# A change to a kernel

A Trainium2 kernel in Tile for eight cores. Each change is traced through the code before it is run; then its result is given, and at the end why.

## The inputs

From the reference program:

~~~python
kernel_name = 'mk_flamingo_gated_d1_seqx_r4_0f1a32'
~~~

The reference program's inputs, by name, type and shape, before any split over the cores:

~~~text
x: bfloat16 [2, 1024, 256]
ctx_1024: bfloat16 [2, 77, 256]
g_xattn: bfloat16 [1]
g_ffn: bfloat16 [1]
L0_xattn_Wq: bfloat16 [256, 256]
L0_xattn_bq: bfloat16 [256]
L0_xattn_Wk: bfloat16 [256, 256]
L0_xattn_bk: bfloat16 [256]
L0_xattn_Wv: bfloat16 [256, 256]
L0_xattn_bv: bfloat16 [256]
L0_xattn_Wo: bfloat16 [256, 256]
L0_xattn_bo: bfloat16 [256]
L0_ffn_w_gate: bfloat16 [704, 256]
L0_ffn_w_up: bfloat16 [704, 256]
L0_ffn_w_down: bfloat16 [256, 704]
~~~

## The kernel

This version passes the check below.

~~~python
import math
from contextlib import ExitStack
import concourse.bass as bass
import concourse.tile as tile
from concourse import mybir
F32 = mybir.dt.float32
BF = mybir.dt.bfloat16
F16 = mybir.dt.float16
U16 = mybir.dt.uint16
A = mybir.AluOpType
AF = mybir.ActivationFunctionType
AX = mybir.AxisListType
ET = mybir.EngineType
GROUPS = [list(range(8))]
RND = 1.5 * 2.0**32
QS = 2.0**14
def input_shard_spec():
    return {
        "x": ("core_a", ("core_b", "hbm"), None),
        "ctx_1024": ("core_a", None, None),
        "L0_ffn_w_gate": (("core_a", "core_b", "hbm"), None),
        "L0_ffn_w_up": (("core_a", "core_b", "hbm"), None),
        "L0_ffn_w_down": (("core_a", "core_b", "hbm"), None),
    }
def kernel(tc, ins, outs):
    nc = tc.nc
    v, s, g, t, sy = nc.vector, nc.scalar, nc.gpsimd, nc.tensor, nc.sync
    x = ins["x"][:, :, :].rearrange("o (t p) d -> p (o t) d", p=128)
    out = outs[0][:, :, :].flatten().rearrange("(r t p d) -> t p r d", t=2, p=128, d=256)
    lowp = nc.allow_low_precision(reason="bf16 quantization scales")
    GH = [list(range(0, 6)), list(range(6, 12)), list(range(12, 16))]
    GB = [0, 96, 160]
    with (
        tc.tile_pool(name="sb", bufs=1) as P,
        tc.tile_pool(name="w2", bufs=4) as P2,
        tc.tile_pool(name="ps", bufs=1, space=bass.MemoryType.PSUM) as PS,
        lowp,
    ):
        def mm(o, l, r, start=True, stop=True, **kw):
            t.matmul(o, lhsT=l, rhs=r, start=start, stop=stop, **kw)
        def mmx(o, l, r, start=False):
            mm(o, l, r, start=start, stop=True, skip_group_check=True)
        def T(shape, dt, name):
            return PS.tile(shape, dt, name=name, tag="T", bufs=1)
        def M(shape, dt, name):
            return PS.tile(shape, dt, name=name, tag="M", bufs=2)
        def X(shape, dt, name):
            return PS.tile(shape, dt, name=name, tag="X1", bufs=1)
        def B(shape, dt, name):
            return psb[0].tile(shape, dt, name=name, tag="S", bufs=psb[1])
        psb_stack = ExitStack()
        psb = [psb_stack.enter_context(tc.tile_pool(name="psb", bufs=1, space=bass.MemoryType.PSUM)), 2]
        def split_banks():
            psb_stack.close()
            psb[:] = [psb_stack.enter_context(tc.tile_pool(name="psg", bufs=1, space=bass.MemoryType.PSUM)), 4]
        s.preload_act_table_set("natural_log_exp_and_others")
        stack = ExitStack()
        stack.enter_context(tc.manual_schedule(engines={ET.DVE, ET.Activation, ET.PE, ET.SP, ET.Pool}))
        def wload(eng, nm):
            w = P.tile([128, 2, 256], BF, name=nm)
            eng.dma_start(w[:], ins["L0_xattn_" + nm][:, :].rearrange("(k p) d -> p k d", p=128))
            return w
        rows = P.tile([128, 3, 256], BF, name="rows")
        def bload(eng, i, nm):
            eng.dma_start(rows[:, i, :], ins["L0_xattn_" + nm][:].unsqueeze(0).broadcast_to([128, 256]))
        xs = P.tile([128, 2, 256], BF, name="xs")
        ctx = P.tile([128, 256], BF, name="ctx")
        wgu = P.tile([128, 2, 256], BF, name="wgu")
        wd = P.tile([128, 176], BF, name="wd")
        wo = P.tile([128, 3, 256], BF, name="wo")
        woc = P.tile([128, 3, 256], BF, name="woc")
        wom = P.tile([128, 3], F32, name="wom")
        xc = P.tile([128, 2, 256], BF, name="xc")
        gl = P.tile([128, 2], BF, name="gl")
        sy.dma_start(xs[:], x)
        s.dma_start(ctx[:77, :], ins["ctx_1024"][:, :, :].rearrange("o p d -> p (o d)"))
        wk = wload(sy, "Wk")
        bload(sy, 0, "bk")
        wq = wload(sy, "Wq")
        bload(sy, 1, "bq")
        sy.dma_start(wgu[:88, 0, :], ins["L0_ffn_w_gate"][:, :])
        sy.dma_start(wgu[:88, 1, :], ins["L0_ffn_w_up"][:, :])
        wv = wload(sy, "Wv")
        for e in range(2):
            for c in range(2):
                p = 64 * e + 32 * c
                sy.dma_start(wd[p : p + 32, :], ins["L0_ffn_w_down"][:, 352 * c + 176 * e : 352 * c + 176 * e + 176])
        sy.dma_start(wo[:, :2], ins["L0_xattn_Wo"][:, :].rearrange("(k p) d -> p k d", p=128))
        c128 = P.tile([128, 128], BF, name="c128")
        v.memset(c128[:], 1.0 / 128)
        kT = P.tile([128, 3, 77], BF, name="kT")
        v.memset(kT[96:128], 1.0)
        vaug = P.tile([128, 16, 17], BF, name="vaug")
        v.memset(vaug[:, :, 16:17], 1.0)
        neg = P.tile([128, 2], F32, name="neg")
        v.memset(neg[:], -1.0)
        lnk = P.tile([128, 1], F32, name="lnk")
        v.memset(lnk[:], math.log(1e-12 * QS))
        eps = P.tile([128, 1], F32, name="eps")
        v.memset(eps[:], 1e-5)
        kfl = 1e-12 * QS
        half = P.tile([128, 2], F32, name="half")
        v.memset(half[:, 0:1], -0.5)
        v.memset(half[:, 1:2], 0.5)
        ident = P.tile([128, 128], BF, name="ident")
        g.memset(ident[:], 0.0)
        g.affine_select(out=ident[:], in_=ident[:], compare_op=A.not_equal, fill=1.0, base=0, pattern=[[-1, 128]], channel_multiplier=1)
        m6 = P.tile([128, 6, 1], BF, name="m6")
        g.memset(m6[:], 1.0)
        g.affine_select(out=m6[:96], in_=m6[:96], compare_op=A.is_ge, fill=0.0, base=0, pattern=[[-16, 6], [0, 1]], channel_multiplier=1)
        g.affine_select(out=m6[:96], in_=m6[:96], compare_op=A.is_ge, fill=0.0, base=15, pattern=[[16, 6], [0, 1]], channel_multiplier=-1)
        g.affine_select(out=m6[96:128], in_=m6[96:128], compare_op=A.is_equal, fill=0.0, base=0, pattern=[[-1, 6], [0, 1]], channel_multiplier=1)
        ident2 = P.tile([128, 64], BF, name="ident2")
        odz = P.tile([128, 16, 2, 11], BF, name="odz")
        mxp = P.tile([128, 6, 128], BF, name="mxp")
        g.memset(mxp[:], 0.0)
        bload(g, 2, "bv")
        g.dma_start(gl[:, 0:1], ins["g_xattn"][:].unsqueeze(0).broadcast_to([128, 1]))
        g.dma_start(wo[:, 2, :], ins["L0_xattn_bo"][:].unsqueeze(0).broadcast_to([128, 256]))
        g.dma_start(gl[:, 1:2], ins["g_ffn"][:].unsqueeze(0).broadcast_to([128, 1]))
        mask = P.tile([128, 6, 77], BF, name="mask")
        s.copy(mask[:], m6[:].broadcast_to([128, 6, 77]))
        def warm(n):
            wm = B([128, 128], F32, "wm")
            for _ in range(n):
                mm(wm[:], c128[:], c128[:])
        def quant(src_red, src_j, np_, n, nb, guard, tag, qcuts=(0, 16), ocuts=None, eng=None, trail=True, fold=None):
            am = P2.tile([128, n, nb], F32, name="am_" + tag)
            v.tensor_reduce(am[:np_], src_red, axis=AX.X, op=A.max, apply_absolute_value=True)
            yield
            sc = P2.tile([128, n, nb], BF, name="sc_" + tag)
            v.tensor_scalar(sc[:np_], am[:np_], QS / 6.0, guard() if callable(guard) else guard, A.mult, A.max)
            yield
            iv = P2.tile([128, n, nb], BF, name="iv_" + tag)
            v.reciprocal(iv[:np_], sc[:np_])
            yield
            q = P2.tile([128, n, 16, nb], F16, name="q_" + tag)
            qi = P2.tile([128, n, 16, nb], F16, name="qi_" + tag)
            o = P2.tile([128, n, 16, nb], BF, name="o_" + tag)
            js, jo = ([slice(a, b) for a, b in zip(c, c[1:])] for c in (qcuts, ocuts or qcuts))
            for j in js:
                (eng or v).tensor_tensor(q[:np_, :, j], src_j[:, :, j], iv[:np_].unsqueeze(2).broadcast_to([np_, n, j.stop - j.start, nb]), A.mult)
                yield
            for j in js:
                v.tensor_scalar(qi[:np_, :, j].bitcast(U16), q[:np_, :, j].bitcast(U16), RND, -RND, A.add, A.add)
            yield
            for j in jo if fold is None else ():
                v.tensor_tensor(o[:np_, :, j], qi[:np_, :, j], sc[:np_].unsqueeze(2).broadcast_to([np_, n, j.stop - j.start, nb]), A.mult)
            for e in range(2) if fold is not None else ():
                r = slice(64 * e, 64 * e + 64)
                g.tensor_tensor(fold[r, :, e], qi[r, 0], sc[r].broadcast_to([64, 16, nb]), A.mult)
            if trail:
                yield
            return o
        evg = P.tile([128, 8, 4, 88], BF, name="evg")
        evd = P.tile([128, 8, 3, 64], BF, name="evd")
        CH = [slice(117 * k, 117 * k + 118) for k in range(3)]
        mg = P.tile([128, 4, 88], BF, name="mg")
        md = P.tile([128, 3, 64], BF, name="md")
        g.memset(md[96:128], 0.0)
        tg = P.tile([128, 2], F32, name="tg")
        def gu_quant():
            og = yield from quant(wgu[:88].rearrange("p u (b j) -> p u b j", j=16), wgu[:88].rearrange("p u (b j) -> p u j b", j=16), 88, 2, 16, 1e-12 * QS, "g", eng=g)
            yield
            pg = M([128, 4, 88], BF, "pg")
            ogf = og[:88].rearrange("p u j b -> p u (j b)")
            for u in range(2):
                for k in range(2):
                    t.transpose(pg[:, 2 * u + k, :], ogf[:, u, k * 128 : k * 128 + 128], ident[:88, :88])
            yield
            v.tensor_copy(mg[:], pg[:])
        def run(gen, n=99):
            for _ in range(n):
                if next(gen, 0) == 0:
                    return
        def both(a, b):
            la = lb = 1
            while la or lb:
                la = la and next(a, 0) != 0
                lb = lb and next(b, 0) != 0
        def both2(a, b, n):
            for _ in range(n):
                run(a, 1)
                run(b, 1)
        gq = gu_quant()
        mv1 = P.tile([128, 2, 2], F32, name="mv1")
        r1 = P.tile([128, 2, 1], F32, name="r1")
        ln1 = P.tile([128, 2, 1], F32, name="ln1")
        xn = P.tile([128, 2, 256], BF, name="xn")
        xnT = P.tile([128, 2, 256], BF, name="xnT")
        kmask = P.tile([128, 16, 77], BF, name="kmask")
        qT = P.tile([128, 3, 256], BF, name="qT")
        def ln1_act(tt):
            s.activation(ln1[:, tt], mv1[:, tt, 1:2], AF.Ln, bias=eps[:], scale=1.0)
            s.activation(r1[:, tt], ln1[:, tt], AF.Exp, scale=-0.5)
        def make_kmask(eng, gi):
            n, h0 = len(GH[gi]), GH[gi][0]
            eng.tensor_tensor(kmask[:, h0 : h0 + n], kT[:, gi, :].unsqueeze(1).broadcast_to([128, n, 77]), mask[:, 6 - n :], A.mult)
        def k_proj(g0, n, pk):
            for i in range(n):
                ms = slice(GB[g0 + i], GB[g0 + i] + 96)
                for k in range(2):
                    mm(pk[:96, i, :77], wk[:, k, ms], ctxT[:, k, :], start=(k == 0), stop=False)
                mm(pk[:96, i, :77], rows[:, 0, ms], c128[:, :77], start=False)
            s.copy(kT[:96, g0 : g0 + n], pk[:96, :n, :77])
        def x_tr(tt):
            px = M([128, 2, 128], BF, "px")
            for k in range(2):
                t.transpose(px[:, k, :], xn[:, tt, k * 128 : k * 128 + 128], ident[:])
            s.copy(xnT[:, :, tt * 128 : tt * 128 + 128], px[:])
        pqs = {}
        def q_evac(tt):
            s.copy(qT[:96, :, tt * 128 : tt * 128 + 128], pqs[tt][:96])
        def q_proj(tt, g0, n, pq, evac=True):
            ts_ = slice(tt * 128, tt * 128 + 128)
            for i in range(n):
                ms = slice(GB[g0 + i], GB[g0 + i] + 96)
                mm(pq[:96, i], rows[:, 1, ms], c128[:], start=True, stop=False)
                for k in range(2):
                    mm(pq[:96, i], wq[:, k, ms], xnT[:, k, ts_], start=False, stop=(k == 1))
            if evac:
                s.copy(qT[:96, g0 : g0 + n, ts_], pq[:96])
            pqs[tt] = pq
        for tt in range(2):
            st = P2.tile([128, 6], F32, name="st")
            v.bn_stats(st[:], xs[:, tt, :])
            v.bn_aggr(mv1[:, tt, :], st[:])
        warm(20)
        pt = M([128, 2, 128], BF, "pt")
        for k in range(2):
            t.transpose(pt[:, k, :77], ctx[:77, k * 128 : k * 128 + 128], ident[:77, :77])
        warm(6)
        ctxT = P.tile([128, 2, 77], BF, name="ctxT")
        s.copy(ctxT[:], pt[:, :, :77])
        for tt in range(2):
            ln1_act(tt)
            v.tensor_scalar(xc[:, tt, :], xs[:, tt, :], mv1[:, tt, 0:1], None, A.subtract)
            v.tensor_scalar(xn[:, tt, :], xs[:, tt, :], mv1[:, tt, 0:1], r1[:, tt, :], A.subtract, A.mult)
        k_proj(2, 1, M([128, 1, 78], F32, "pk"))
        make_kmask(g, 2)
        k_proj(0, 2, B([128, 2, 78], F32, "pk"))
        make_kmask(v, 0)
        make_kmask(g, 1)
        x_tr(0)
        x_tr(1)
        run(gq, 2)
        q_proj(0, 2, 1, T([128, 1, 128], F32, "pq"))
        q_proj(0, 0, 2, B([128, 2, 128], F32, "pq"))
        def d_quant():
            yield from quant(
                wd[:].rearrange("p (o b j) -> p o b j", o=1, j=16),
                wd[:].rearrange("p (o b j) -> p o j b", o=1, j=16), 128, 1, 11, 1e-12 * QS, "d", fold=odz)
            yield
            pd = B([128, 3, 64], F32, "pd")
            odf = odz[:].rearrange("p j e b -> p (j e b)")
            for k, c in enumerate(CH):
                mm(pd[:118, k, :], odf[:, c], ident2[:])
            yield
            s.activation(md[:118], pd[:118], AF.Copy, scale=tg[:118, 1:2])
            g.memset(md[0:1, 1:3], 0.0)
        def gather(dst, src):
            with tc.collective(replica_groups=GROUPS, shared_outs=[dst], sems=1) as cc:
                n = cc.remote_dma_broadcast_einops(dst, src, remote_sem=cc.sems[0], repeat="R p k f -> S p R k f")
                cc.wait_inc(cc.sems[0], n, acquire=[dst])
        c128g = P.tile([128, 128], BF, name="c128g")
        x1s = []
        def tanh_g():
            eg = P.tile([128, 2], F32, name="eg")
            s.activation(eg[:], gl[:], AF.Exp, scale=2.0)
            ei = P.tile([128, 2], F32, name="ei")
            g.tensor_scalar(eg[:], eg[:], 1.0, 1.0, A.add, A.mult)
            g.tensor_tensor(ei[:], eg[:], neg[:], A.pow)
            g.tensor_scalar(tg[:], ei[:], -2.0, 1.0, A.mult, A.add)
            g.tensor_scalar(c128g[:], c128[:], tg[:, 0:1], 1.0, A.mult, A.mult)
        pvs = []
        def v_proj():
            pv = X([128, 256], F32, "pv")
            for k in range(2):
                mm(pv[:77, :], ctxT[:, k, :], wv[:, k, :], start=(k == 0), stop=False)
            yield
            mm(pv[:77, :], c128[:, :77], rows[:, 2, :], start=False)
            pvs.append(pv)
        def v_evac():
            s.copy(vaug[:77, :, :16], pvs[0][:77, :].rearrange("p (h d) -> p h d", h=16))
        def wo_mean(i):
            if i == 1:
                v.tensor_scalar(woc[:, i, :], wo[:, i, :], -1.0 / 256, 0.0, A.mult, A.add, accum_out=wom[:, i : i + 1])
            else:
                s.activation(woc[:, i, :], wo[:, i, :], AF.Copy, scale=-1.0 / 256, accum_out=wom[:, i : i + 1])
        def centre_wo():
            g.tensor_tensor(woc[:], wo[:], wom[:].unsqueeze(2).broadcast_to([128, 3, 256]), A.add)
        cs = {}
        def c_base(tt, pool):
            cs[tt] = pool([128, 256], F32, "c1" if tt else "c0")
            mmx(cs[tt][:], ident[:], xc[:, tt, :], start=True)
            mmx(cs[tt][:], c128g[:], woc[:, 2, :])
        def x1_all():
            x1 = X([128, 2, 256], F32, "x1")
            x1s.append(x1)
            mmx(x1[:], ident[:], xs[:], start=True)
            mmx(x1[:], c128g[:], wo[:, 2:3, :].broadcast_to([128, 2, 256]))
            yield
            for tt in range(2):
                for k in range(2):
                    mmx(x1[:, tt, :], oT[:, k, tt * 128 : tt * 128 + 128], wo[:, k, :])
        sms, pms, exs, avs, obs, rss = {}, {}, {}, {}, {}, {}
        units = [(0, 2), (0, 0), (0, 1), (1, 0), (1, 1), (1, 2)]
        def att_sm(u):
            tt, gi = units[u]
            ts_, n, h0 = slice(tt * 128, tt * 128 + 128), len(GH[gi]), GH[gi][0]
            sms[u] = M([128, n, 77], F32, "sm")
            mm(sms[u][:], qT[:96, gi, ts_], kmask[:96, h0 : h0 + n, :])
        def att_max(u):
            n = len(GH[units[u][1]])
            v.tensor_reduce(mxp[:, u, 102 - n : 102], sms[u][:], axis=AX.X, op=A.max, negate=True)
        def att_pm(u):
            tt, gi = units[u]
            pm = T([128, 128], BF, "pm")
            t.transpose(pm[:], mxp[:, u, :], ident[:])
            pms[u] = pm
        def att_cp(u):
            tt, gi = units[u]
            pm = pms[u]
            (s.copy if u < 3 else v.tensor_copy)(qT[96:128, gi, tt * 128 : tt * 128 + 128], pm[96:128, :])
        def att_ss(u, then_exp=True):
            tt, gi = units[u]
            ts_, n, h0 = slice(tt * 128, tt * 128 + 128), len(GH[gi]), GH[gi][0]
            ss = B([128, 8, 128], F32, "ss")
            for i in range(n):
                mm(ss[:77, i, :], kmask[:, h0 + i, :], qT[:, gi, ts_])
            exs[u] = ss
            if then_exp:
                att_exp(u)
        def att_exp(u):
            n, ss = len(GH[units[u][1]]), exs[u]
            ex = P2.tile([128, 6, 128], BF, name="ex")
            s.activation(ex[:77, :n], ss[:77, :n], AF.Exp, scale=0.25)
            exs[u] = ex
        def att_c(u):
            tt, gi = units[u]
            n, h0 = len(GH[gi]), GH[gi][0]
            if u == 5:
                av, h1 = M([128, n, 17], F32, "av"), 0
                avs[2] = av
            else:
                if u % 3 == 0:
                    avs[tt] = (T if tt else X)([128, 12 if tt else 16, 17], F32, "av")
                av, h1 = avs[tt], h0
            for i in range(n):
                mm(av[:, h1 + i, :], exs[u][:77, i, :], vaug[:77, h0 + i, :])
        oT = P.tile([128, 2, 256], BF, name="oT")
        def o_rs(i):
            n = (16, 12, 4)[i]
            rss[i] = P2.tile([128, n, 1], F32, name=f"rs{i}")
            v.reciprocal(rss[i][:], avs[i][:, :, 16:17])
        def o_ob(i):
            n, h0 = (16, 12, 4)[i], (0, 0, 12)[i]
            if i < 2:
                obs[i] = P2.tile([128, 16, 16], BF, name="ob")
            v.scalar_tensor_tensor(obs[min(i, 1)][:, h0 : h0 + n], avs[i][:, :, :16], tg[:, 0:1], rss[i][:].broadcast_to([128, n, 16]), A.mult, A.mult)
        def att_x(tt):
            ts_ = slice(tt * 128, tt * 128 + 128)
            po = M([128, 2, 128], BF, "po")
            obf = obs[tt][:].rearrange("p h d -> p (h d)")
            for k in range(2):
                t.transpose(po[:, k, :], obf[:, k * 128 : k * 128 + 128], ident[:])
            yield
            v.tensor_copy(oT[:, :, ts_], po[:])
            yield
            for k in range(2):
                mmx(cs[tt][:], oT[:, k, ts_], woc[:, k, :])
        eout = P.tile([128, 2, 8, 256], BF, name="eout")
        rrs, xqTs, hbs, hTs, hts = {}, {}, {}, {}, {}
        junk = P.tile([128, 256], BF, name="junk")
        def var2(tt):
            ssq = P2.tile([128, 1], F32, name="ssq")
            s.activation(junk[:], cs[tt][:], AF.Square, accum_out=ssq[:])
            rr = P2.tile([128, 2], F32, name="rr")
            if tt == 0:
                lv = P2.tile([128, 1], F32, name="lv")
                s.activation(lv[:], ssq[:], AF.Ln, bias=eps[:], scale=1.0 / 256)
                s.activation(rr[:, 1:2], lv[:], AF.Exp, bias=lnk[:], scale=0.5)
                s.activation(rr[:, 0:1], lv[:], AF.Exp, scale=-0.5)
            else:
                w = P2.tile([128, 1], F32, name="w")
                g.tensor_scalar(w[:], ssq[:], kfl * kfl / 256, kfl * kfl * 1e-5, A.mult, A.add)
                g.tensor_tensor(rr[:, 1:2], w[:], half[:, 1:2], A.pow)
                ws.append(w)
            rrs[tt] = rr
        ws = []
        def scale2():
            rr = rrs[1]
            g.tensor_tensor(rr[:, 0:1], ws[0][:], half[:, 0:1], A.pow)
            g.tensor_scalar(rr[:, 0:1], rr[:, 0:1], kfl, 1.0, A.mult, A.mult)
        def x_quant(tt):
            xq = yield from quant(
                cs[tt][:].rearrange("p (o b j) -> p o b j", o=1, j=16),
                cs[tt][:].rearrange("p (o b j) -> p o j b", o=1, j=16), 128, 1, 16, lambda: rrs[tt][:, 1:2], "x", (0, 8, 16))
            yield
            pxqs = []
            xqf = xq[:].rearrange("p o j b -> p (o j b)")
            for k in range(2):
                pxqs.append(M([128, 128], BF, "pxq"))
                t.transpose(pxqs[k][:], xqf[:, k * 128 : k * 128 + 128], ident[:])
            yield
            xqT = P2.tile([128, 2, 128], BF, name="xqT")
            for k in range(2):
                s.copy(xqT[:, k], pxqs[k][:])
            xqTs[tt] = xqT
        def gate_up(tt, cp):
            gs = []
            for u in range(2):
                gu = B([128, 512], F32, "gu")
                gs.append(gu)
                for k in range(2):
                    mm(gu[:, :352], xqTs[tt][:, k, :], evg[:, 4 * cp : 4 * cp + 4, 2 * u + k, :], start=(k == 0), stop=(k == 1))
            yield
            sg = P2.tile([128, 16, 22], BF, name="sg")
            s.activation(sg[:], gs[0][:, :352].rearrange("p (b j) -> p j b", j=16), AF.Silu, scale=rrs[tt][:, 0:1])
            yield
            up = P2.tile([128, 16, 22], BF, name="up")
            s.activation(up[:], gs[1][:, :352].rearrange("p (b j) -> p j b", j=16), AF.Copy, scale=rrs[tt][:, 0:1])
            hbs[tt, cp] = (sg, up)
        def h_chain(tt, cp):
            sg, up = hbs[tt, cp]
            last = (tt, cp) == (1, 1)
            hb = P2.tile([128, 1, 16, 22], BF, name="hb")
            (g if tt else v).tensor_tensor(hb[:, 0], up[:], sg[:], A.mult)
            yield
            o = yield from quant(hb[:].rearrange("p c j b -> p c b j"), hb[:], 128, 1, 22, 1e-12 * QS, "h", (0, 12, 16) if last else (0, 16), (0, 12, 16) if tt + cp else (0, 16), trail=False)
            of = o[:].rearrange("p c j b -> p (c j b)")
            hT = P2.tile([128, 3, 128], BF, name="hT")
            hTs[tt, cp] = hT
            phs = []
            for k0, k1 in ((0, 1), (1, 2), (2, 3)) if last else ((0, 2), (2, 3)) if tt + cp else ((0, 3),):
                ph = (B if tt + cp else M)([128, k1 - k0, 128], BF, "ph")
                phs.append((ph, k0, k1))
                for k in range(k0, k1):
                    t.transpose(ph[:118, k - k0, :], of[:, CH[k]], ident[:])
            yield
            if tt + cp == 0:
                s.copy(hT[:118, :2], phs[0][0][:118, :2])
                s.copy(hT[:118, 2:], phs[0][0][:118, 2:])
                phs = []
            for ph, k0, k1 in phs:
                (v.tensor_copy if last and k0 != 1 else s.copy)(hT[:118, k0:k1], ph[:118])
            yield
        def down(tt, cp, ks=range(3)):
            for k in ks:
                mmx(x1s[0][:, tt, :], hTs[tt, cp][:118, k], evd[:118, :, k, 32 * cp : 32 * cp + 32])
        CUTS = [[0, 40, 80, 112, 128], [0, 24, 60, 96, 128]]
        PSS = [[slice(a, b) for a, b in zip(c, c[1:])] for c in CUTS]
        def send(cc, tt):
            ot = P2.tile([128, 256], BF, name="ot")
            s.copy(ot[:], x1s[0][:, tt])
            return [cc.remote_dma_broadcast_einops(eout[ps, tt], ot[ps], remote_sem=sem, repeat="R p f -> S p R f") for ps, sem in zip(PSS[tt], cc.sems[4 * tt :])]
        def receive(cc, eng, tt, n, e):
            ps = PSS[tt][e]
            cc.wait_inc(cc.sems[4 * tt + e], n[e], acquire=[eout[ps, tt]])
            eng.dma_start(out[tt][ps], eout[ps, tt])
        dq = d_quant()
        vp, a0, a1 = v_proj(), att_x(0), att_x(1)
        att_sm(0)
        q_proj(1, 0, 3, B([128, 3, 128], F32, "pq"), False)
        att_sm(1)
        tanh_g()
        wo_mean(2)
        att_max(0)
        run(gq, 2)
        att_pm(0)
        q_evac(1)
        att_cp(0)
        wo_mean(0)
        att_sm(2)
        att_max(1)
        run(vp)
        att_ss(0, False)
        att_pm(1)
        att_cp(1)
        att_exp(0)
        att_sm(3)
        att_max(2)
        att_pm(2)
        att_cp(2)
        v_evac()
        att_max(3)
        att_sm(4)
        att_ss(1)
        att_max(4)
        att_pm(3)
        att_cp(3)
        att_sm(5)
        att_ss(2)
        att_max(5)
        att_pm(4)
        att_c(0)
        att_ss(3)
        att_cp(4)
        run(gq, 1)
        wo_mean(1)
        centre_wo()
        g.memset(odz[:], 0.0)
        g.tensor_tensor(ident2[:], ident[:, :64], ident[:, 64:], A.add)
        att_pm(5)
        att_c(1)
        run(gq, 1)
        att_cp(5)
        att_c(2)
        o_rs(0)
        att_ss(4)
        run(gq, 2)
        o_ob(0)
        att_ss(5)
        run(gq)
        gather(evg[:], mg[:])
        run(a0, 1)
        c_base(0, X)
        run(a0, 1)
        run(dq, 1)
        att_c(3)
        att_c(4)
        o_rs(1)
        run(a0)
        var2(0)
        att_c(5)
        q0, q1 = x_quant(0), x_quant(1)
        split_banks()
        s.preload_act_table_set("silu_and_others")
        run(dq, 1)
        warm(8)
        o_rs(2)
        o_ob(1)
        run(q0, 1)
        o_ob(2)
        run(q0, 2)
        run(a1, 1)
        c_base(1, T)
        warm(4)
        run(a1, 1)
        run(a1)
        var2(1)
        run(q0, 4)
        run(dq, 1)
        run(q0, 2)
        run(q1, 1)
        run(q0)
        run(dq, 2)
        run(q1, 1)
        run(dq, 1)
        scale2()
        g00, g01, g10, g11 = (gate_up(tt, cp) for tt in range(2) for cp in range(2))
        run(g00)
        run(g01, 1)
        run(dq, 2)
        hc = {n: h_chain(tt, cp) for n, tt, cp in (("A", 0, 0), ("B", 0, 1), ("C", 1, 0), ("D", 1, 1))}
        run(q1, 4)
        run(hc["A"], 1)
        run(q1, 3)
        run(g01)
        run(dq)
        gather(evd[:], md[:])
        run(q1)
        xa = x1_all()
        run(xa, 1)
        run(g10, 1)
        run(g11, 1)
        run(xa)
        run(g10)
        run(g11)
        for n in "ABABABABABACBDBA":
            run(hc[n], 1)
        down(0, 0)
        for n in "BC":
            run(hc[n], 1)
        down(0, 1)
        with tc.collective(replica_groups=GROUPS, shared_outs=[eout[:]], sems=8) as cc:
            n0 = send(cc, 0)
            warm(10)
            for n in "CCDCDCDCDCDD":
                run(hc[n], 1)
            run(hc["D"], 1)
            down(1, 0)
            run(hc["D"])
            down(1, 1)
            for e in range(3):
                receive(cc, sy, 0, n0, e)
            n1 = send(cc, 1)
            receive(cc, s, 0, n0, 3)
            for e in range(4):
                receive(cc, sy, 1, n1, e)
        stack.close()
        psb_stack.close()
~~~

## The check

Each version is built for the chip and then run in the instruction-level simulator with its race detector on. The run must end, and the outputs must be finite and agree with the reference within bounds. A version can fail by a data race, a semaphore race, a deadlock, NaN or inf, wrong values, a read of memory that it has not written, or a refusal by the build. The simulator fills memory that was never written with NaN and refuses most reads of bytes that still belong to an earlier tile. Tile gives a tile its slot at its first write; tiles of one tag take their slots in the order in which the code first writes them, while other ready work may be reordered; a deadlock over slots is found when the kernel is built. The race detector takes semaphore waits and drains, with what follows from them, as order. Queue order serves between TensorE's matmuls and transposes, except in the row-tile case below; on another engine it does not order a compute instruction's write after an earlier compute instruction's read, whatever the distance. It also counts as data races, when nothing orders them, two engines on one PSUM bank and 32-partition quadrant, reads included; two matmuls from different row tiles of one tiling mode into one bank and quadrant; and two Pool instructions in which different Q7 cores both read or both write the same 16 partitions, the cores being counted from each operand's start partition. A wait on an engine's compute instruction covers its earlier compute instructions. Most reads of SBUF or PSUM bytes last written under another tensor's name are refused, padding included.

## Change 1, to the kernel above

~~~diff
--- before.py
+++ after.py
@@ -290,8 +290,14 @@
         def centre_wo():
             g.tensor_tensor(woc[:], wo[:], wom[:].unsqueeze(2).broadcast_to([128, 3, 256]), A.add)
         cs = {}
+        cw = []
+        def c_eps():
+            cw.append(T([128, 257], F32, "c1"))
+            v.memset(cw[0][:, 256:257], math.sqrt(256e-5))
+            cs[1] = cw[0][:, :256]
         def c_base(tt, pool):
-            cs[tt] = pool([128, 256], F32, "c1" if tt else "c0")
+            if tt == 0:
+                cs[tt] = pool([128, 256], F32, "c0")
             mmx(cs[tt][:], ident[:], xc[:, tt, :], start=True)
             mmx(cs[tt][:], c128g[:], woc[:, 2, :])
         def x1_all():
@@ -371,10 +377,13 @@
                 mmx(cs[tt][:], oT[:, k, ts_], woc[:, k, :])
         eout = P.tile([128, 2, 8, 256], BF, name="eout")
         rrs, xqTs, hbs, hTs, hts = {}, {}, {}, {}, {}
-        junk = P.tile([128, 256], BF, name="junk")
+        junk = P.tile([128, 257], BF, name="junk")
         def var2(tt):
             ssq = P2.tile([128, 1], F32, name="ssq")
-            s.activation(junk[:], cs[tt][:], AF.Square, accum_out=ssq[:])
+            if tt == 0:
+                s.activation(junk[:, :256], cs[tt][:], AF.Square, accum_out=ssq[:])
+            else:
+                s.activation(junk[:], cw[0][:], AF.Square, scale=kfl / 16, accum_out=ssq[:])
             rr = P2.tile([128, 2], F32, name="rr")
             if tt == 0:
                 lv = P2.tile([128, 1], F32, name="lv")
@@ -382,10 +391,8 @@
                 s.activation(rr[:, 1:2], lv[:], AF.Exp, bias=lnk[:], scale=0.5)
                 s.activation(rr[:, 0:1], lv[:], AF.Exp, scale=-0.5)
             else:
-                w = P2.tile([128, 1], F32, name="w")
-                g.tensor_scalar(w[:], ssq[:], kfl * kfl / 256, kfl * kfl * 1e-5, A.mult, A.add)
-                g.tensor_tensor(rr[:, 1:2], w[:], half[:, 1:2], A.pow)
-                ws.append(w)
+                g.tensor_tensor(rr[:, 1:2], ssq[:], half[:, 1:2], A.pow)
+                ws.append(ssq)
             rrs[tt] = rr
         ws = []
         def scale2():
@@ -527,6 +534,7 @@
         split_banks()
         s.preload_act_table_set("silu_and_others")
         run(dq, 1)
+        c_eps()
         warm(8)
         o_rs(2)
         o_ob(1)
~~~

### Trace

1. The hunks in order.
   - Hunk 1 adds the list `cw` and `c_eps()`. That function takes a `T` tile `[128, 257]` F32 named "c1", memsets column 256 on VectorE, and sets `cs[1] = cw[0][:, :256]`. `c_base` now allocates only for `tt == 0`.
   - Hunk 2 widens `junk` to 257 bf16. For `tt == 1`, `var2` runs `Square` over `cw[0][:]` (257 columns) with `scale=kfl / 16`.
   - Hunk 3 drops tile `w` and its `tensor_scalar`. `rr[:, 1:2]` becomes `ssq` to the power 0.5, and `ws.append(ssq)` replaces `ws.append(w)`.
   - Hunk 4 calls `c_eps()` after `run(dq, 1)` and before `warm(8)`, `o_rs(2)` and `o_ob(1)`.

2. The arithmetic of hunks 2 and 3. The old value was w = ssq·kfl²/256 + kfl²·1e-5. The new sum is Σ(c·kfl/16)² over 256 columns, plus (sqrt(256e-5)·kfl/16)². The first part is kfl²/256·Σc². The second is kfl²/256·256e-5 = kfl²·1e-5. The two agree. With kfl = 1.6384e-8, kfl/16 is 1.024e-9, squares are about 1e-18 and the sum is about 2.7e-16, all normal in fp32. `junk` in bf16 has the same exponent range and nothing reads it. Values are not the trouble here.

3. Does the extra column survive the first matmul? `mmx(cs[tt][:], ident[:], xc[:, tt, :], start=True)` writes columns 0..255. The Trainium skill's PSUM page says that `first_mm` clears has_written bits over the bank and not the data, so column 256 keeps the memset value. No matmul writes column 256. The tile is 1028 bytes, within one 2048-byte bank. The memset is a 4-byte dtype into PSUM from VectorE, which is legal. Every byte that `Square` reads is written under the name "c1": column 256 by the memset, the rest by the matmuls.

4. Operands of hunk 3: `g.tensor_tensor(rr[:, 1:2], ssq[:], half[:, 1:2], A.pow)` reads SBUF only, so GpSimd is allowed. `ssq` is a `P2` tile with bufs=4 and two allocations in all, so it is still alive when `scale2` reads `ws[0]`. `kfl` is assigned near the constants, well before the call. `cw` is filled by `c_eps()` before `c_base(1, T)` and `var2(1)` use it.

5. Now the slot of "c1". `T` is `PS.tile(shape, dt, name=name, tag="T", bufs=1)`: one slot. Its users in code order of first write:
   - `pq` from `q_proj(0, 2, 1, T(...))`, read by the `s.copy` inside that same call.
   - `pm` for u = 0..5. Each is read by its `att_cp(u)` before the next `att_pm`: `att_cp(0)` before `att_pm(1)`, `att_cp(3)` before `att_pm(4)`, `att_cp(4)` before `att_pm(5)`.
   - `av` from `att_c(3)`: `u % 3 == 0` with `tt = 1` gives `(T if tt else X)([128, 12, 17])`, which becomes `avs[1]`. `att_cp(5)`, the last reader of `pm` 5, stands before it.
   - "c1". It was first written in `c_base(1, T)` and is now first written in `c_eps()`.

6. Who reads `avs[1]`, and when? `att_c(4)` writes its columns 6..11. `att_c(5)` takes an `M` tile and does not touch it. `o_rs(1)` reads `avs[1][:, :, 16:17]` and stands right after `att_c(4)`, before `c_eps()`. `o_ob(1)` runs `v.scalar_tensor_tensor(obs[min(i, 1)]..., avs[i][:, :, :16], ...)` with i = 1, so it reads `avs[1][:, :, :16]`. That is the last access of the tile. `o_ob(2)` reads `avs[2]`, in `M`.

7. Order before the change: `run(dq, 1)`, `warm(8)`, `o_rs(2)`, `o_ob(1)`, `run(q0, 1)`, `o_ob(2)`, `run(q0, 2)`, `run(a1, 1)`, `c_base(1, T)`. The first write of "c1" was a PE matmul behind `o_ob(1)`, so the slot could be released.
   Order after: `run(dq, 1)`, `c_eps()`, `warm(8)`, `o_rs(2)`, `o_ob(1)`. The memset of "c1" now precedes `o_ob(1)`.

8. Can the memset get its slot? The one "T" slot belongs to `avs[1]` until all its accessors are done, `o_ob(1)` included. The memset is a `v` instruction, and `o_ob(1)` is also a `v` instruction, later in the code. The question is whether VectorE may run `o_ob(1)` first. The kernel enters `tc.manual_schedule(engines={ET.DVE, ET.Activation, ET.PE, ET.SP, ET.Pool})`, and `stack.close()` stands only at the end, so DVE is listed over this whole stretch. The name and the hand-interleaved body say that the code order is the queue order on those engines. The memset then stands at the head of DVE waiting for a release that depends on an instruction behind it.

9. Is there another slot or release? `split_banks()` closes and reopens only `psb`, which serves `B`; `T` comes from `PS` and its `bufs=1` is unchanged. No early release of `avs[1]` is printed. `o_ob(1)` itself depends on `rss[1]` (done), `tg` (done) and `obs[1]` from `P2` (free), and it is a `v` instruction, so nothing lets another engine do its read. The cycle is: memset "c1" → release of `av` → `o_ob(1)` → memset, by DVE order.

10. The remaining places. `junk` grows by two bytes per partition, too little to sum. The matmul after the memset shares a bank with it, and Tile orders that RAW/WAW pair by its bank tracking. `run(dq, 1)` just before `c_eps()` is a DVE step of the d chain and does not touch "T". No removed block carried a wait written by hand.

11. Weighing. Arithmetic, bytes and operand rules hold. The one fault is the early first write of "c1" in a one-slot tag while `avs[1]` still awaits `o_ob(1)` on the same manually ordered engine. It depends on no timing, and it would vanish if DVE were free to be reordered, against the `manual_schedule` line. The forecast is a deadlock over the "T" slot, found while the kernel is built.

Verdict before the run: it deadlocks (chance of passing: 4 in 100).

### Result

The version deadlocked.

~~~text
concourse.bass_interp.DeadlockException: Deadlock detected!
Tile c1_476 (needed by I-477, InstMemset from kernel.py::296) is waiting for a slot of tag 'T' of pool 'ps' (bufs=1); all of that tag's slots are held by av_440.
If the tiles on a line above must be live at the same time, raise bufs= for their tag or give some of them another tag.
Core 0, ins I-488, InstReciprocal from kernel.py::361 deadlocked waiting for instruction I-477, InstMemset from kernel.py::296 to start in instruction I-488
Core 0, ins I-490, InstTensorScalarPtr from kernel.py::366 deadlocked waiting for instruction I-488, InstReciprocal from kernel.py::361 to start in instruction I-490
Core 0, ins I-492, InstTensorReduce from kernel.py::129 deadlocked waiting for instruction I-490, InstTensorScalarPtr from kernel.py::366 to start in instruction I-492
Core 0, ins I-493, InstTensorScalarPtr from kernel.py::366 deadlocked waiting for instruction I-488, InstReciprocal from kernel.py::361 to complete in instruction I-493
Core 0, ins I-493, InstTensorScalarPtr from kernel.py::366 deadlocked waiting for instruction I-492, InstTensorReduce from kernel.py::129 to start in instruction I-493
Core 0, ins I-495, InstTensorScalarPtr from kernel.py::132 deadlocked waiting for instruction I-492, InstTensorReduce from kernel.py::129 to complete in instruction I-495
Core 0, ins I-495, InstTensorScalarPtr from kernel.py::132 deadlocked waiting for instruction I-493, InstTensorScalarPtr from kernel.py::366 to start in instruction I-495
Core 0, ins I-497, InstReciprocal from kernel.py::135 deadlocked waiting for instruction I-495, InstTensorScalarPtr from kernel.py::132 to complete in instruction I-497
Core 0, ins I-499, InstMatmult from kernel.py::372 deadlocked waiting for instruction I-490, InstTensorScalarPtr from kernel.py::366 to complete in instruction I-499
Core 0, ins I-500, InstMatmult from kernel.py
~~~

## Trying a fix

Steps 7 and 8 found this fault: `c1_476`, needed by memset I-477, waits for the one "T" slot held by `av_440`, while `o_ob(1)` stands behind it on VectorE. `c_eps()` must follow `o_ob(1)` and precede `c_base(1, T)`; directly before the latter serves.

~~~diff
--- before.py
+++ after.py
@@ -535,5 +535,4 @@
         s.preload_act_table_set("silu_and_others")
         run(dq, 1)
-        c_eps()
         warm(8)
         o_rs(2)
@@ -543,4 +542,5 @@
         run(q0, 2)
         run(a1, 1)
+        c_eps()
         c_base(1, T)
         warm(4)
~~~

The memset now stands behind the last read of `avs[1]`, so the slot can be released. The VectorE steps of `q0` in front of it need only `var2(0)`, not "c1", so no new cycle appears. The memset still precedes the `start=True` matmul, which leaves column 256 alone, and the slot count is unchanged. What remains is a fault that the deadlock hid, in the read of the 257 columns or in the small squares; both look sound. Chance of passing: 90 in 100.

The patched version passed the check.

The run confirms that the moved `c_eps()` cures the slot cycle and that the 257-column `Square` and the pow pass; the patched version was not run on a chip. Only the early position of the memset is given up. `c_base(1, T)` now waits for the memset and so also for the two `q0` steps of `run(q0, 2)` in front of it on VectorE; directly after `o_ob(1)` is another place. The forecast's "need only `var2(0)`" is false: the reduce of `q0` reads `cs[0]`.

## Why change 1 failed

The deciding rule is that a tile takes its slot at its first write, and that a one-slot tag frees it only after the holder's last access; the first half is the check's statement, and the message shows the second at work, with the slot held by `av_440`. In the original kernel the first write of "c1" was a TensorE matmul in `c_base(1, T)`, already behind `o_ob(1)`, so the VectorE queue never stood in front of its own release.

On a chip. The build stops while the instructions are being ordered, so no program exists and nothing reaches a chip.

The trace in hindsight. Steps 5 to 8 decided it.

Step 8 took the fixed VectorE order from the name `manual_schedule` and the hand-interleaved body, which is an inference; the waits to start in the message bear it out. The cycle in step 9 omits the link through `o_rs(2)`, which the message prints. The patched version keeps the `Square` over 257 columns and the pow on `ssq`, so what steps 2 to 4 judged sound has passed the check.

To carry over. When a change moves the first write of a tile onto another engine or to an earlier line, list the accesses of the tile whose slot it must take over. Check that none of them waits for the new first write, whether by standing behind it on the same hand-ordered engine or through instructions on other engines.
